# A change to a kernel

A Trainium2 kernel in raw Bass. Each change is traced through the code before it is run; then its result is given, and at the end why.

## The inputs

From the reference program:

~~~python
kernel_name = 'mk_gnn_resnorm_d1_gnn_r32_f2fc92'
~~~

The reference program's inputs, by name, type and shape:

~~~text
x: float32 [3125, 160]
src: int32 [103125]
dst: int32 [103125]
edge_attr_4: float32 [103125, 4]
edge_attr_64: float32 [103125, 64]
node_vec1: float32 [3125, 1]
L0_gnn_lin1_ws: float32 [64, 64]
L0_gnn_lin1_wv: float32 [32, 32]
L0_gnn_fc_w1: float32 [64, 64]
L0_gnn_fc_w2: float32 [64, 224]
L0_gnn_sc_ws: float32 [64, 96]
L0_gnn_sc_wv: float32 [32, 32]
L0_gnn_lin2_ws: float32 [96, 96]
L0_gnn_lin2_wv: float32 [128, 32]
~~~

## The kernel

This version passes the check below.

~~~python
import math
import numpy as np
import concourse.bass as bass
from concourse import mybir
from concourse.alu_op_type import AluOpType as ALU
F32 = mybir.dt.float32
F32R = mybir.dt.float32r
I32 = mybir.dt.int32
ACT = mybir.ActivationFunctionType
AX = mybir.AxisListType
P = 128
S_CH, V_CH = 64, 32
FEAT = S_CH + 3 * V_CH
HID = 64
W_COLS = 2 * S_CH + 3 * V_CH
O_S = 96
O_ALL = O_S + 3 * V_CH
COMP = 4
WINDOW = 32
PROD = 2 * S_CH + 9 * V_CH
TILES = 7
UNIT = TILES * P
STEPS = [(0, 1), (2, 3), (4, 5), (6,)]
GROUPS = [(ab, ts) for ts in STEPS for ab in (0, 1)]
NG = len(GROUPS)
ORDER = [(ab, t) for ab, ts in GROUPS for t in ts]
SLOTS = len(ORDER)
FIRST = [sum(len(ts) for _, ts in GROUPS[:g]) for g in range(NG)]
PAIR_ATTR = SLOTS * COMP
INDEX_COLS = [(FIRST[2 * q], FIRST[2 * q + 1] + len(STEPS[q])) for q in range(len(STEPS))]
HALF = FIRST[4]
HALVES = [(0, 4 * P), (4 * P, UNIT)]
C_PA = 0
C_PB = C_PA + P
C_W1 = C_PB + P
C_W2 = C_W1 + P
C_OUT = C_W2 + W_COLS
OUT_S = V_CH
OUT_V = (P, P + V_CH, 0)
TERMS = [(0, P), (OUT_S, P + V_CH), (OUT_S, P + V_CH), (0, P), (2 * V_CH, P), (2 * V_CH, P), (0, P)]
TERM_AT = [C_OUT + sum(n for _, n in TERMS[:t]) for t in range(len(TERMS))]
W_PACK = C_OUT + sum(n for _, n in TERMS)
CROSS = [(0, 2, -1, 1), (1, 0, -1, 2), (1, 2, 1, 0), (2, 0, 1, 1), (0, 1, 1, 2), (2, 1, -1, 0)]
def build(nc, xa_d, xb_d, x_d, src_d, dst_tiles_d, dst_units_d, attr_d, edges_d, node_d, weights_d, out_d, n_nodes):
    node_tiles = math.ceil((n_nodes + 1) / P)
    NN = node_tiles * P
    n_units = dst_units_d.shape[0]
    pairs = n_units // 2
    last_base = NN - WINDOW
    last_rows = n_nodes - (node_tiles - 1) * P
    max_passes = math.ceil((n_nodes + 1) / WINDOW)
    assert n_nodes <= last_base and 0 < last_rows <= P
    sb = lambda name, shape, dt=F32: nc.alloc_sbuf_tensor(name, shape, dt)
    sem = nc.alloc_semaphore
    weights = sb("weights", [P, W_PACK])
    node_attr = sb("node_attr", [P, node_tiles])
    attr = sb("attr", [P, (pairs + 1) * PAIR_ATTR])
    rel = sb("rel", [P, pairs * SLOTS])
    dst_tiles = sb("dst_tiles", [P, pairs * SLOTS], I32)
    dst_units = sb("dst_units", [n_units, UNIT], I32)
    edges = sb("edges", [P, UNIT])
    index = [sb(f"index{q}", [P, b - a], I32) for q, (a, b) in enumerate(INDEX_COLS)]
    ident = sb("ident", [P, P])
    ones = sb("ones", [P, P])
    iota = sb("iota", [P, WINDOW])
    sums_1 = sb("sums_1", [P, NN])
    sums_v = sb("sums_v", [P, 6 * NN])
    lo = sb("lo", [n_units, 1])
    hi = sb("hi", [n_units, 1])
    span = sb("span", [n_units, 1], I32)
    span_windows = sb("span_windows", [n_units, 1], I32)
    passes = sb("passes", [n_units, 1])
    diag = sb("diag", [n_units, 2 * n_units])
    unit_rows = sb("unit_rows", [P, 2 * n_units])
    pair_passes = sb("pair_passes", [P, pairs])
    total = sb("total", [P, 1])
    base_i = sb("base_i", [P, n_units], I32)
    passes_i = sb("passes_i", [P, pairs + 1], I32)
    ARENA = 2 * NN + node_tiles * FEAT
    arena = sb("arena", [P, ARENA])
    xa = arena[:, 0:NN]
    xb = arena[:, NN:2 * NN]
    h_all = arena[:, 2 * NN:].rearrange("p (i c) -> p i c", c=FEAT)
    at = [0]
    def cut(n):
        at[0] += n
        assert at[0] <= ARENA
        return arena[:, at[0] - n:at[0]]
    sums_sb = cut(2 * PROD).rearrange("p (u c) -> p u c", u=2)
    onehot = cut(SLOTS * WINDOW)
    y_at = at[0]
    gathered = cut(SLOTS * FEAT).rearrange("p (j c) -> p j c", c=FEAT)
    products = cut(NG * 2 * PROD).rearrange("p (g t c) -> p g t c", g=NG, t=2)
    y_all = arena[:, y_at:y_at + node_tiles * FEAT].rearrange("p (i c) -> p i c", c=FEAT)
    Y_FIRST = SLOTS
    selector = sb("selector", [P, SLOTS * P])
    hidden = sb("hidden", [P, UNIT])
    hidden_parts = sb("hidden_parts", [P, 2 * UNIT], F32R)
    w2_high = sb("w2_high", [P, W_COLS], F32R)
    w2_low = sb("w2_low", [P, W_COLS], F32R)
    small = sb("small", [P, 2 * O_S + 2 * FEAT + 2 * 6])
    eps = sb("eps", [P, 1])
    gate_sb = small[:, 0:2 * O_S].rearrange("p (s c) -> p s c", s=2)
    stage_y = small[:, 2 * O_S:2 * O_S + 2 * FEAT].rearrange("p (s c) -> p s c", s=2)
    bn = small[:, 2 * O_S + 2 * FEAT:].rearrange("p (s c) -> p s c", s=2)
    moments = sb("moments", [P, node_tiles * 2])
    std = sb("std", [P, node_tiles])
    banks = [nc.alloc_psum_tensor(f"bank{i}", [P, 512], F32) for i in range(8)]
    w_ps = banks[0:4]
    sums_ps = banks[4:6]
    turned_ps = banks[6]
    hidden_ps = banks[7]
    turned = turned_ps[:, :]
    last_turned_ps = hidden_ps
    out_ps = banks[0:6]
    table = nc.dram_tensor("h_table", [NN, FEAT], F32, kind="Internal").ap()
    X_SPLIT = (0, 4, 10, 17, node_tiles)
    TABLE_SPLIT = (0, 11, 21, node_tiles)
    WEIGHT_SPLIT = (0, C_W1, C_OUT, W_PACK)
    NORM_SPLIT = (0, 9, node_tiles - 8, node_tiles)
    s_weights = [sem(f"{what}_weights_loaded") for what in ("projection", "mlp", "output")]
    s_nodes = sem("node_attr_loaded")
    s_x = [sem(f"x_loaded{i}") for i in range(len(X_SPLIT) - 1)]
    s_dstu = sem("dst_units_loaded")
    s_dstt = sem("dst_tiles_loaded")
    s_attr = sem("attr_loaded")
    s_ones = sem("ones_made")
    s_const = sem("constants_made")
    s_const_step = sem("constant_steps")
    s_lin1 = sem("lin1_scaled")
    s_out_w = sem("output_weights_scaled")
    s_xb_zero = sem("x_b_rows_zeroed")
    s_h_mm = sem("h_multiplied")
    s_h_sb = sem("h_scaled")
    s_table = sem("table_stored")
    s_diag = sem("unit_diagonals_made")
    s_rows = sem("unit_rows_multiplied")
    s_ctl = sem("loop_counts_ready")
    s_chain = sem("vector_step_done")
    s_rel = sem("window_moved")
    s_edges = [sem(f"edges_half{i}_loaded") for i in range(2)]
    s_index = [sem(f"index{q}_loaded") for q in range(len(INDEX_COLS))]
    s_gather = [sem(f"tile{j}_gathered") for j in range(SLOTS)]
    s_slot = sem("gather_slots_free")
    s_hid_mm = sem("hidden_multiplied")
    s_hid = sem("hidden_high_part_ready")
    s_split = sem("hidden_low_part_ready")
    s_w2 = sem("w2_split")
    s_w = sem("mlp_weights_ready")
    s_prod = sem("products_ready")
    s_onehot = sem("onehot_ready")
    s_sel = sem("selector_ready")
    s_agg = sem("group_summed")
    s_copied = [sem("sums_a_copied"), sem("sums_b_copied")]
    s_turned = sem("sums_transposed")
    s_added = sem("sums_added")
    s_zeroed = sem("accumulators_zeroed")
    s_xsum = sem("x_placed_in_accumulators")
    s_xr = [sem("first_x_rows_loaded"), sem("last_x_rows_loaded")]
    s_fin = sem("output_multiplied")
    s_gate = sem("gate_ready")
    s_yv = sem("residual_ready")
    s_mom = sem("moments_ready")
    s_std = sem("std_ready")
    s_rstd = sem("reciprocal_of_std_ready")
    s_norm = sem("rows_normalised_by_gpsimd")
    s_norm_v = sem("rows_normalised_by_vector")
    s_out = sem("output_stored")
    def w_of(rows, col, n):
        return weights[rows[0]:rows[1], col:col + n]
    def passes_of(eng, v):
        return eng.value_load(passes_i[0:1, bass.ds(v, 1)], min_val=1, max_val=max_passes)
    def counted(eng, reg):
        return eng.snap(reg, min_val=0, max_val=pairs * max_passes)
    WARM_UP = 8
    STORE_SPLIT = (0, 9, node_tiles - 8, node_tiles - 4, node_tiles - 1)
    NORM_DVE = node_tiles - 6
    def batch_parts(a, b):
        if b < node_tiles:
            return [(P, a, b)]
        return [(P, a, b - 1), (last_rows, b - 1, b)]
    def normalise(eng, i):
        rows = last_rows if i == node_tiles - 1 else P
        y = y_all[0:rows, i, :]
        return eng.tensor_scalar(y, y, moments[0:rows, 2 * i:2 * i + 1], std[0:rows, i:i + 1],
                                 ALU.subtract, ALU.mult)
    with nc.Block() as block:
        @block.sync
        def _(sp):
            def load_weights(k):
                a, b = WEIGHT_SPLIT[k:k + 2]
                sp.dma_start(weights[:, a:b], weights_d[:, a:b]).then_inc(s_weights[k], 16)
            def load_x(k):
                a, b = (t * P for t in X_SPLIT[k:k + 2])
                sp.dma_start(xa[:, a:b], xa_d[:, a:b]).then_inc(s_x[k], 16)
                sp.dma_start(xb[3 * V_CH:P, a:b], xb_d[:, a:b]).then_inc(s_x[k], 16)
            load_weights(0)
            load_x(0)
            load_x(1)
            sp.dma_start(dst_units[:, :], dst_units_d).then_inc(s_dstu, 16)
            load_x(2)
            load_x(3)
            load_weights(1)
            sp.dma_start(dst_tiles[:, :], dst_tiles_d).then_inc(s_dstt, 16)
            load_weights(2)
            sp.dma_start(attr[:, 0:PAIR_ATTR], attr_d[:, 0:PAIR_ATTR]).then_inc(s_attr, 16)
            sp.wait_ge(s_ctl, 1)
            with sp.register("sync_iteration") as reg:
                sp.reg_mov(reg, 0)
                with sp.Fori(0, pairs) as v:
                    n = passes_of(sp, v)
                    with sp.Fori(0, n):
                        it = counted(sp, reg)
                        for half, (a, b) in enumerate(HALVES):
                            sp.wait_ge(s_hid_mm, it * 2 + (half + 1))
                            sp.dma_start(edges[:, a:b],
                                         edges_d[bass.ds(v, 1), :, a:b].rearrange("a p n -> (a p) n"))\
                              .then_inc(s_edges[half], 16)
                        for q, (a, b) in enumerate(INDEX_COLS):
                            sp.wait_ge(s_prod, it * NG + 2 * (q + 1))
                            sp.dma_start(index[q][:, :],
                                         src_d[bass.ds(v, 1), :, a:b].rearrange("a p n -> (a p) n"))\
                              .then_inc(s_index[q], 16)
                        sp.reg_add(reg, reg, 1)
                    c = bass.ds((v + 1) * PAIR_ATTR, PAIR_ATTR)
                    sp.dma_start(attr[:, c], attr_d[:, c]).then_inc(s_attr, 16)
                it = counted(sp, reg)
                for half, (a, b) in enumerate(HALVES):
                    sp.wait_ge(s_hid_mm, it * 2 + (half + 1))
                    sp.dma_start(edges[:, a:b], edges_d[pairs - 1, :, a:b]).then_inc(s_edges[half], 16)
                sp.dma_start(sums_1[S_CH:P, :], xa_d[0:S_CH, :]).then_inc(s_xsum, 16)
                for i, v_i in enumerate((xa_d[S_CH:S_CH + V_CH, :], xa_d[S_CH + V_CH:P, :], xb_d)):
                    sp.dma_start(sums_v[3 * V_CH:P, 2 * i * NN:(2 * i + 1) * NN], v_i).then_inc(s_xsum, 16)
                sp.wait_ge(s_prod, it * NG + NG)
                sp.dma_start(y_all[:, 0:Y_FIRST, :], x_d[0:Y_FIRST * P, :].rearrange("(i p) c -> p i c", p=P))\
                  .then_inc(s_xr[0], 16)
                sp.wait_ge(s_agg, it * NG + NG)
            full = node_tiles - 1
            sp.dma_start(y_all[:, Y_FIRST:full, :],
                         x_d[Y_FIRST * P:full * P, :].rearrange("(i p) c -> p i c", p=P)).then_inc(s_xr[1], 16)
            sp.dma_start(y_all[0:last_rows, full, :], x_d[full * P:n_nodes, :]).then_inc(s_xr[1], 16)
            for a, b in zip(STORE_SPLIT, STORE_SPLIT[1:]):
                sp.wait_ge(s_norm, min(b, NORM_DVE))
                if b > NORM_DVE:
                    sp.wait_ge(s_norm_v, b - NORM_DVE)
                sp.dma_start(out_d[a * P:b * P, :].rearrange("(i p) c -> p i c", p=P), y_all[:, a:b, :])\
                  .then_inc(s_out, 16)
            sp.wait_ge(s_norm_v, node_tiles - NORM_DVE)
            sp.dma_start(out_d[full * P:n_nodes, :], y_all[0:last_rows, full, :]).then_inc(s_out, 16)
            sp.wait_ge(s_out, len(STORE_SPLIT) * 16)
        @block.gpsimd
        def _(pool):
            pool.memset(ones[:, :], 1.0).then_inc(s_ones, 1)
            pool.memset(xb[0:3 * V_CH, :], 0.0).then_inc(s_xb_zero, 1)
            pool.memset(eps[:, :], 1e-5).then_inc(s_const, 1)
            pool.memset(ident[:, :], 0.0).then_inc(s_const_step, 1)
            pool.wait_ge(s_const_step, 1)
            pool.affine_select(out=ident[:, :], in_=ident[:, :], compare_op=ALU.not_equal, fill=1.0, base=0,
                               pattern=[[-1, P]], channel_multiplier=1).then_inc(s_const, 1)
            pool.iota(iota[:, :], pattern=[[1, WINDOW]], base=0, channel_multiplier=0,
                      allow_small_or_imprecise_dtypes=True).then_inc(s_const, 1)
            pool.memset(sums_v[0:3 * V_CH, :], 0.0).then_inc(s_zeroed, 1)
            pool.wait_ge(s_ctl, 1)
            with pool.register("pool_iteration") as reg:
                pool.reg_mov(reg, 0)
                with pool.Fori(0, pairs) as v:
                    n = passes_of(pool, v)
                    with pool.Fori(0, n):
                        it = counted(pool, reg)
                        for g, (ab, ts) in enumerate(GROUPS):
                            if g % 2 == 0:
                                pool.wait_ge(s_index[g // 2], it * 16 + 16)
                            pool.wait_ge(s_prod, it * NG + (g + 1))
                            pool.sem_inc(s_slot, 1)
                            for j in range(FIRST[g], FIRST[g] + len(ts)):
                                col = j - INDEX_COLS[g // 2][0]
                                pool.wait_ge(s_table, 3 * 16)
                                pool.indirect_dma_start(
                                    out=gathered[:, j, :], out_offset=None, in_=table,
                                    in_offset=bass.IndirectOffsetOnAxis(ap=index[g // 2][:, col:col + 1], axis=0))\
                                    .then_inc(s_gather[j], 16)
                        pool.reg_add(reg, reg, 1)
            for b in range(len(NORM_SPLIT) - 1):
                pool.wait_ge(s_rstd, b + 1)
                for i in range(NORM_SPLIT[b], min(NORM_SPLIT[b + 1], NORM_DVE)):
                    normalise(nc.gpsimd, i).then_inc(s_norm, 1)
        @block.scalar
        def _(act):
            act.dma_start(node_attr[:, :], node_d).then_inc(s_nodes, 16)
            act.wait_ge(s_nodes, 16)
            for i in range(node_tiles):
                act.wait_ge(s_h_mm, i + 1)
                nc.scalar.activation(h_all[:, i, :], w_ps[i % 4][:, 0:FEAT], ACT.Copy, scale=node_attr[:, i:i + 1])\
                  .then_inc(s_h_sb, 1)
                if i + 1 in TABLE_SPLIT:
                    a = TABLE_SPLIT[TABLE_SPLIT.index(i + 1) - 1]
                    act.wait_ge(s_h_sb, i + 1)
                    act.dma_start(table[a * P:(i + 1) * P, :].rearrange("(i p) c -> p i c", p=P),
                                  h_all[:, a:i + 1, :]).then_inc(s_table, 16)
            def silu(k, half, first):
                a, b = HALVES[half]
                act.wait_ge(s_hid_mm, k * 2 + (half + 3))
                if not first:
                    act.wait_ge(s_w, (k - 1) * NG + 4 * (half + 1))
                    act.wait_ge(s_split, (k - 1) * 2 + (half + 1))
                nc.scalar.activation(hidden[:, a:b], hidden_ps[:, 0:b - a], ACT.Silu, scale=1 / math.sqrt(HID))
                for u in (0, 1):
                    r = slice(u * HID, (u + 1) * HID)
                    last = nc.scalar.activation(hidden_parts[r, u * UNIT + a:u * UNIT + b], hidden_ps[r, 0:b - a],
                                                ACT.Silu, scale=1 / math.sqrt(HID))
                last.then_inc(s_hid, 1)
            silu(0, 0, True)
            silu(0, 1, True)
            act.wait_ge(s_ctl, 1)
            n_it = act.value_load(passes_i[0:1, pairs:pairs + 1], min_val=pairs, max_val=pairs * max_passes)
            with act.Fori(0, n_it) as it:
                silu(it + 1, 0, False)
                silu(it + 1, 1, False)
                for u in (0, 1):
                    act.wait_ge(s_agg, it * NG + (2 * NG - 1 + u))
                    act.wait_ge(s_turned, it * 2 + (u + 1))
                    nc.scalar.activation(sums_sb[:, u, :], sums_ps[u][:, 0:PROD], ACT.Copy)\
                      .then_inc(s_copied[u], 1)
            for i in range(node_tiles):
                rows = last_rows if i == node_tiles - 1 else P
                act.wait_ge(s_fin, i + 1)
                if i >= 2:
                    act.wait_ge(s_yv, i - 1)
                nc.scalar.activation(gate_sb[0:rows, i % 2, :], out_ps[i % len(out_ps)][0:rows, OUT_S:OUT_S + O_S],
                                     ACT.Sigmoid, scale=node_attr[0:rows, i:i + 1]).then_inc(s_gate, 1)
                if i + 1 == node_tiles or i in NORM_SPLIT[1:]:
                    b = node_tiles if i + 1 == node_tiles else i
                    a = NORM_SPLIT[NORM_SPLIT.index(b) - 1]
                    act.wait_ge(s_mom, b)
                    variance = moments[:, :].rearrange("p (i m) -> p i m", m=2)[:, :, 1]
                    for r, lo_tile, hi_tile in batch_parts(a, b):
                        last = nc.scalar.activation(std[0:r, lo_tile:hi_tile], variance[0:r, lo_tile:hi_tile],
                                                    ACT.Sqrt, bias=eps[0:r, :])
                    last.then_inc(s_std, 1)
        @block.vector
        def _(dve):
            chain = [0]
            def link(ins):
                chain[0] += 1
                ins.then_inc(s_chain, 1)
                dve.wait_ge(s_chain, chain[0])
            def scale(rows, col, n, by):
                w = w_of(rows, col, n)
                return nc.vector.tensor_scalar(w, w, by, None, ALU.mult)
            dve.sem_inc(s_prod, NG)
            dve.sem_inc(s_added, 2)
            dve.wait_ge(s_weights[0], 16)
            scale((0, S_CH), C_PA, P, 1 / math.sqrt(S_CH))
            scale((S_CH, P), C_PA, P, 1 / math.sqrt(V_CH))
            scale((3 * V_CH, P), C_PB, P, 1 / math.sqrt(V_CH)).then_inc(s_lin1, 1)
            dve.wait_ge(s_dstu, 16)
            nc.vector.tensor_reduce(lo[:, :], dst_units[:, :], AX.X, ALU.min)
            link(nc.vector.tensor_reduce(hi[:, :], dst_units[:, :], AX.X, ALU.max))
            link(nc.vector.tensor_tensor(span[:, :], hi[:, :], lo[:, :], ALU.subtract))
            link(nc.vector.tensor_scalar(span_windows[:, :], span[:, :], int(math.log2(WINDOW)), None,
                                         ALU.logical_shift_right))
            link(nc.vector.tensor_scalar(passes[:, :], span_windows[:, :], 1.0, None, ALU.add))
            dve.wait_ge(s_const, 3)
            eye = ident[0:n_units, 0:n_units]
            nc.vector.tensor_scalar(diag[:, 0:n_units], eye, lo[:, 0:1], None, ALU.mult)
            nc.vector.tensor_scalar(diag[:, n_units:], eye, passes[:, 0:1], None, ALU.mult).then_inc(s_diag, 1)
            dve.wait_ge(s_weights[1], 16)
            w2 = w_of((0, P), C_W2, W_COLS)
            link(nc.vector.tensor_copy(w2_high[:, :], w2))
            nc.vector.tensor_tensor(w2_low[:, :], w2, w2_high[:, :].bitcast(F32), ALU.subtract).then_inc(s_w2, 1)
            dve.wait_ge(s_rows, 1)
            link(nc.vector.tensor_copy(unit_rows[:, :], turned[:, 0:2 * n_units]))
            by_pair = unit_rows[:, n_units:].rearrange("p (v u) -> p v u", u=2)
            link(nc.vector.tensor_tensor(pair_passes[:, :], by_pair[:, :, 0], by_pair[:, :, 1], ALU.max))
            link(nc.vector.tensor_reduce(total[:, :], pair_passes[:, :], AX.X, ALU.add))
            nc.vector.tensor_copy(base_i[:, :], unit_rows[:, 0:n_units])
            nc.vector.tensor_copy(passes_i[:, 0:pairs], pair_passes[:, :])
            link(nc.vector.tensor_copy(passes_i[:, pairs:], total[:, :]))
            dve.sem_inc(s_ctl, 1)
            dve.wait_ge(s_dstt, 16)
            rel_v = rel[:, :].rearrange("p (v j) -> p v j", j=SLOTS)
            dst_v = dst_tiles[:, :].rearrange("p (v j) -> p v j", j=SLOTS)
            starts = unit_rows[:, 0:n_units].rearrange("p (v u) -> p v u", u=2)
            for u in (0, 1):
                quads = slice(0, 12)
                r = rel_v[:, :, quads].rearrange("p v (q u t) -> p v q u t", u=2, t=2)[:, :, :, u, :]
                d = dst_v[:, :, quads].rearrange("p v (q u t) -> p v q u t", u=2, t=2)[:, :, :, u, :]
                m = starts[:, :, u:u + 1].rearrange("p v (a b) -> p v a b", b=1).to_broadcast([P, pairs, 3, 2])
                nc.vector.tensor_tensor(r, d, m, ALU.subtract)
            link(nc.vector.tensor_tensor(rel_v[:, :, 12:14], dst_v[:, :, 12:14], starts, ALU.subtract))
            dve.sem_inc(s_rel, 1)
            dve.wait_ge(s_weights[2], 16)
            c = 1 / math.sqrt(HID) / math.sqrt(16.0)
            width = lambda a, b: sum(n for _, n in TERMS[a:b])
            scale((0, S_CH), TERM_AT[0], width(0, 1), c / math.sqrt(96.0))
            scale((S_CH, P), TERM_AT[0], width(0, 1), 1 / math.sqrt(S_CH))
            scale((0, V_CH), TERM_AT[1], width(1, 4), c / math.sqrt(128.0))
            scale((V_CH, 2 * V_CH), TERM_AT[1], width(1, 4), c / math.sqrt(96.0) / math.sqrt(3.0))
            scale((3 * V_CH, P), TERM_AT[1], width(1, 4), 1 / math.sqrt(V_CH))
            scale((0, 2 * V_CH), TERM_AT[4], width(4, 7), c / math.sqrt(128.0))
            rows = (2 * V_CH, 3 * V_CH)
            c3 = c / math.sqrt(128.0) / math.sqrt(2.0)
            for i in range(3):
                scale(rows, TERM_AT[1 + i], width(1 + i, 2 + i), CROSS[2 * i][2] * c3)
            for k in range(3):
                last = scale(rows, TERM_AT[4 + k], width(4 + k, 5 + k), CROSS[5 - 2 * k][2] * c3)
            last.then_inc(s_out_w, 1)
            nc.vector.memset(sums_1[0:S_CH, :], 0.0).then_inc(s_zeroed, 1)
            dve.wait_ge(s_h_mm, node_tiles)
            nc.vector.memset(sums_sb[:, 0, :], 0.0).then_inc(s_copied[0], 1)
            nc.vector.memset(sums_sb[:, 1, :], 0.0).then_inc(s_copied[1], 1)
            def multiply(it, g):
                ab, ts = GROUPS[g]
                n, j0 = len(ts), FIRST[g]
                w = w_ps[g % 4]
                dve.wait_ge(s_w, it * NG + (g + 1))
                dve.wait_ge(s_agg, it * NG + (g + 1))
                for k in range(n):
                    dve.wait_ge(s_gather[j0 + k], it * 16 + 16)
                wv = w[:, 0:n * W_COLS].rearrange("p (t c) -> p t c", t=n)
                es = gathered[:, j0:j0 + n, 0:S_CH].rearrange("p t (a c) -> p t a c", a=1)\
                    .to_broadcast([P, n, 2, S_CH])
                nc.vector.tensor_tensor(
                    products[:, g, 0:n, 0:2 * S_CH].rearrange("p t (a c) -> p t a c", a=2),
                    wv[:, :, 0:2 * S_CH].rearrange("p t (a c) -> p t a c", a=2), es, ALU.mult)
                for k in range(n):
                    kinds = wv[:, k, 2 * S_CH:].rearrange("p (i a c) -> p i a c", i=1, a=3)\
                        .to_broadcast([P, 3, 3, V_CH])
                    ev = gathered[:, j0 + k, S_CH:].rearrange("p (i a c) -> p i a c", i=3, a=1)\
                        .to_broadcast([P, 3, 3, V_CH])
                    last = nc.vector.tensor_tensor(
                        products[:, g, k, 2 * S_CH:].rearrange("p (i a c) -> p i a c", i=3, a=3),
                        kinds, ev, ALU.mult)
                last.then_inc(s_prod, 1)
            def split(k, half):
                a, b = HALVES[half]
                dve.wait_ge(s_hid, k * 2 + (half + 1))
                for u in (0, 1):
                    own, other = (slice(x * HID, (x + 1) * HID) for x in (u, 1 - u))
                    last = nc.vector.tensor_tensor(
                        hidden_parts[other, u * UNIT + a:u * UNIT + b], hidden[own, a:b],
                        hidden_parts[own, u * UNIT + a:u * UNIT + b].bitcast(F32), ALU.subtract)
                last.then_inc(s_split, 1)
            def hot_of(half):
                n = (HALF, SLOTS - HALF)[half]
                return n, onehot[:, half * HALF * WINDOW:(half * HALF + n) * WINDOW].rearrange("p (j n) -> p j n", n=WINDOW)
            def point(it, v, half):
                n, hot = hot_of(half)
                r = rel[:, bass.ds(v * SLOTS + half * HALF, n)].rearrange("p (j n) -> p j n", n=1)\
                    .to_broadcast([P, n, WINDOW])
                io = iota[:, :].rearrange("p (j n) -> p j n", j=1).to_broadcast([P, n, WINDOW])
                dve.wait_ge(s_rel, it + 1)
                nc.vector.tensor_tensor(hot, io, r, ALU.is_equal).then_inc(s_onehot, 1)
            def select(it, v, half):
                n, hot = hot_of(half)
                a = half * HALF
                dve.wait_ge(s_onehot, it * 2 + (half + 1))
                dve.wait_ge(s_attr, v * 16 + 16)
                dve.wait_ge(s_agg, it * NG + 4 * (half + 1))
                e = attr[:, bass.ds((v * SLOTS + a) * COMP, n * COMP)].rearrange("p (j k n) -> p j k n", k=COMP, n=1)\
                    .to_broadcast([P, n, COMP, WINDOW])
                nc.vector.tensor_tensor(
                    selector[:, a * P:(a + n) * P].rearrange("p (j k n) -> p j k n", k=COMP, n=WINDOW),
                    hot.rearrange("p j (k n) -> p j k n", k=1).to_broadcast([P, n, COMP, WINDOW]), e, ALU.mult)\
                    .then_inc(s_sel, 1)
            def add_sums(it, u, base, bank=turned_ps):
                dve.wait_ge(s_turned, it * 2 + (u + 1))
                dve.wait_ge(s_added, it * 2 + (u + 2))
                def add(tensor, r0, src0, rows, set0, set_step, n_sets, off, stride):
                    ps = bass.AP(bank, src0 * 512 + off, [[512, rows], [stride, n_sets], [1, WINDOW]])
                    acc = tensor[r0:r0 + rows, :].rearrange("p (s n) -> p s n", n=NN)\
                        [:, set0:set0 + set_step * (n_sets - 1) + 1:set_step, bass.ds(base, WINDOW)]
                    return nc.vector.tensor_tensor(acc, ps, acc, ALU.add)
                k0 = WINDOW
                add(sums_1, 0, 0, S_CH, 0, 1, 1, 0, P)
                add(sums_v, 0, S_CH, S_CH, 1, 2, 3, k0 + 2 * WINDOW, -WINDOW)
                add(sums_v, 0, 0, V_CH, 0, 2, 3, P, P)
                add(sums_v, V_CH, V_CH, V_CH, 0, 2, 3, P + k0, P + WINDOW)
                add(sums_v, 2 * V_CH, 2 * V_CH, V_CH, 0, 1, 4, P + k0 + 2 * WINDOW, 2 * WINDOW)
                add(sums_v, 2 * V_CH, 2 * V_CH, V_CH, 4, 1, 2, P + k0 + WINDOW, 2 * P).then_inc(s_added, 1)
            split(0, 0)
            dve.wait_ge(s_zeroed, 2)
            with dve.register("vector_iteration") as reg, dve.register("window_a") as window_a, \
                    dve.register("window_b") as window_b:
                windows = (window_a, window_b)
                dve.reg_mov(reg, 0)
                for w in windows:
                    dve.reg_mov(w, 0)
                at_node = lambda u: dve.snap(windows[u], min_val=0, max_val=last_base)
                def move_window(v, u, j):
                    start = dve.value_load(base_i[0:1, bass.ds(v * 2 + u, 1)], min_val=0, max_val=n_nodes)
                    dve.reg_alu(windows[u], start + j * WINDOW, last_base, ALU.min)
                with dve.Fori(0, pairs) as v:
                    n = passes_of(dve, v)
                    with dve.Fori(0, n) as j:
                        it = counted(dve, reg)
                        point(it, v, 0)
                        split(it, 1)
                        select(it, v, 0)
                        multiply(it, 0)
                        point(it, v, 1)
                        multiply(it, 1)
                        add_sums(it, 0, at_node(0))
                        multiply(it, 2)
                        move_window(v, 0, j)
                        select(it, v, 1)
                        multiply(it, 3)
                        add_sums(it, 1, at_node(1))
                        split(it + 1, 0)
                        move_window(v, 1, j)
                        multiply(it, 4)
                        multiply(it, 5)
                        r = rel[:, bass.ds(v * SLOTS, SLOTS)]
                        nc.vector.tensor_scalar(r, r, -float(WINDOW), None, ALU.add).then_inc(s_rel, 1)
                        multiply(it, 6)
                        multiply(it, 7)
                        dve.reg_add(reg, reg, 1)
                it = counted(dve, reg)
                add_sums(it, 0, at_node(0))
                add_sums(it, 1, at_node(1), last_turned_ps)
            for i in range(node_tiles):
                if i == 0:
                    dve.wait_ge(s_xr[0], 16)
                if i == Y_FIRST:
                    dve.wait_ge(s_xr[1], 32)
                rows = last_rows if i == node_tiles - 1 else P
                a = node_attr[0:rows, i:i + 1]
                o = out_ps[i % len(out_ps)]
                gate = gate_sb[0:rows, i % 2, :]
                t = stage_y[0:rows, i % 2, :]
                dve.wait_ge(s_gate, i + 1)
                nc.vector.scalar_tensor_tensor(out=t[:, 0:S_CH], in0=o[0:rows, OUT_S:OUT_S + S_CH], scalar=a,
                                               in1=gate[:, 0:S_CH], op0=ALU.mult, op1=ALU.mult)
                vectors = t[:, S_CH:].rearrange("p (d k) -> p k d", k=3)
                for k, n in ((0, 2), (2, 1)):
                    last = nc.vector.scalar_tensor_tensor(
                        out=vectors[:, k:k + n, :],
                        in0=o[0:rows, OUT_V[k]:OUT_V[k] + n * V_CH].rearrange("p (k d) -> p k d", k=n), scalar=a,
                        in1=gate[:, S_CH:].rearrange("p (k d) -> p k d", k=1).to_broadcast([rows, n, V_CH]),
                        op0=ALU.mult, op1=ALU.mult)
                link(last)
                y = y_all[0:rows, i, :]
                nc.vector.tensor_tensor(y, y, t, ALU.add).then_inc(s_yv, 1)
                dve.wait_ge(s_yv, i + 1)
                link(nc.vector.bn_stats(bn[0:rows, i % 2, :], y))
                nc.vector.bn_aggr(moments[0:rows, 2 * i:2 * i + 2], bn[0:rows, i % 2, :]).then_inc(s_mom, 1)
                if i + 1 == node_tiles or i - 1 in NORM_SPLIT[1:]:
                    b = NORM_SPLIT.index(node_tiles if i + 1 == node_tiles else i - 1)
                    dve.wait_ge(s_std, b)
                    for r, a, z in batch_parts(NORM_SPLIT[b - 1], NORM_SPLIT[b]):
                        last = nc.vector.reciprocal(std[0:r, a:z], std[0:r, a:z])
                    last.then_inc(s_rstd, 1)
                    if NORM_SPLIT[b] > NORM_DVE:
                        dve.wait_ge(s_rstd, b)
                        for j in range(NORM_DVE, NORM_SPLIT[b]):
                            normalise(nc.vector, j).then_inc(s_norm_v, 1)
        @block.tensor
        def _(pe):
            pe.sem_inc(s_agg, NG)
            pe.sem_inc(s_hid_mm, 2)
            UNIT_ROWS_AFTER = node_tiles // 2
            pe.wait_ge(s_ones, 1)
            for _ in range(WARM_UP):
                nc.tensor.matmul(turned[:, 0:P], ones[:, :], ones[:, :], start=True, stop=True)
            pe.wait_ge(s_lin1, 1)
            pe.wait_ge(s_xb_zero, 1)
            for i in range(node_tiles):
                n0 = i * P
                if i in X_SPLIT:
                    pe.wait_ge(s_x[X_SPLIT.index(i)], 32)
                if i == UNIT_ROWS_AFTER:
                    pe.wait_ge(s_diag, 1)
                    nc.tensor.matmul(turned[:, 0:2 * n_units], ones[0:n_units, :], diag[:, :], start=True,
                                     stop=True).then_inc(s_rows, 1)
                if i >= 4:
                    pe.wait_ge(s_h_sb, i - 3)
                o = w_ps[i % 4]
                nc.tensor.matmul(o[:, 0:P], xa[:, n0:n0 + P], w_of((0, P), C_PA, P),
                                 start=True, stop=False, skip_group_check=True)
                nc.tensor.matmul(o[:, FEAT - P:FEAT], xb[:, n0:n0 + P], w_of((0, P), C_PB, P),
                                 start=False, stop=True, skip_group_check=True).then_inc(s_h_mm, 1)
            def hidden_half(k, half, first=False):
                a, b = HALVES[half]
                pe.wait_ge(s_edges[half], k * 16 + 16)
                if half or not first:
                    pe.wait_ge(s_hid, k * 2 + half)
                nc.tensor.matmul(hidden_ps[:, 0:b - a], w_of((0, P), C_W1, P), edges[:, a:b], start=True, stop=True)\
                  .then_inc(s_hid_mm, 1)
            def mlp(it, g):
                ab, ts = GROUPS[g]
                pe.wait_ge(s_split, it * 2 + (1 + g // 4))
                pe.wait_ge(s_prod, it * NG + (g + 5))
                for k, t in enumerate(ts):
                    for part in (w2_high, w2_low):
                        last = nc.tensor.matmul(w_ps[g % 4][:, k * W_COLS:(k + 1) * W_COLS],
                                                hidden_parts[:, ab * UNIT + t * P:ab * UNIT + (t + 1) * P],
                                                part[:, :], start=part is w2_high, stop=part is w2_low)
                last.then_inc(s_w, 1)
            def sum_group(it, g):
                ab, ts = GROUPS[g]
                if g % 4 == 0:
                    pe.wait_ge(s_sel, it * 2 + (1 + g // 4))
                if g < 2:
                    pe.wait_ge(s_copied[ab], it + 1)
                pe.wait_ge(s_prod, it * NG + (NG + g + 1))
                for k, t in enumerate(ts):
                    j = FIRST[g] + k
                    last = nc.tensor.matmul(sums_ps[ab][:, 0:PROD], selector[:, j * P:(j + 1) * P],
                                            products[:, g, k, :], start=(t == 0), stop=(t == TILES - 1))
                last.then_inc(s_agg, 1)
            def turn(it, u, last_b=False):
                pe.wait_ge(s_copied[u], it + 1)
                if last_b:
                    pe.wait_ge(s_hid, it * 2 + 2)
                else:
                    pe.wait_ge(s_added, it * 2 + (u + 2))
                to = last_turned_ps if last_b else turned_ps
                nc.tensor.transpose(to[:, 0:P], sums_sb[:, u, 0:2 * S_CH], ident[:, :])
                for i in range(3):
                    c0 = 2 * S_CH + i * 3 * V_CH
                    last = nc.tensor.transpose(to[0:3 * V_CH, (i + 1) * P:(i + 2) * P],
                                               sums_sb[:, u, c0:c0 + 3 * V_CH], ident[:, :])
                last.then_inc(s_turned, 1)
            hidden_half(0, 0, True)
            hidden_half(0, 1, True)
            pe.wait_ge(s_w2, 1)
            for g in range(3):
                mlp(0, g)
            pe.wait_ge(s_ctl, 1)
            n_it = pe.value_load(passes_i[0:1, pairs:pairs + 1], min_val=pairs, max_val=pairs * max_passes)
            with pe.Fori(0, n_it) as it:
                mlp(it, 3)
                turn(it, 0)
                mlp(it, 4)
                sum_group(it, 0)
                mlp(it, 5)
                hidden_half(it + 1, 0)
                turn(it, 1)
                mlp(it, 6)
                sum_group(it, 1)
                sum_group(it, 2)
                sum_group(it, 3)
                mlp(it, 7)
                hidden_half(it + 1, 1)
                sum_group(it, 4)
                mlp(it + 1, 0)
                sum_group(it, 5)
                sum_group(it, 6)
                mlp(it + 1, 1)
                mlp(it + 1, 2)
                sum_group(it, 7)
            turn(n_it, 0)
            turn(n_it, 1, last_b=True)
            pe.wait_ge(s_added, n_it * 2 + 4)
            pe.wait_ge(s_out_w, 1)
            pe.wait_ge(s_xsum, 4 * 16)
            for i in range(node_tiles):
                if i >= len(out_ps):
                    pe.wait_ge(s_yv, i - len(out_ps) + 1)
                o = out_ps[i % len(out_ps)]
                n0 = i * P
                sums = [sums_1[:, n0:n0 + P]]
                for c in range(3):
                    sums.append(sums_v[:, 2 * c * NN + n0:2 * c * NN + n0 + P])
                for k in range(3):
                    m0 = (5 - 2 * k) * NN + n0
                    sums.append(sums_v[0:3 * V_CH, m0:m0 + P])
                for t, (col, width) in enumerate(TERMS):
                    last = nc.tensor.matmul(o[:, col:col + width], sums[t],
                                            w_of((0, sums[t].shape[0]), TERM_AT[t], width), start=(t == 0),
                                            stop=(t == len(TERMS) - 1), skip_group_check=True)
                last.then_inc(s_fin, 1)
def kernel(x, src, dst, edge_attr_4, edge_attr_64, node_vec1, L0_gnn_lin1_ws, L0_gnn_lin1_wv, L0_gnn_fc_w1,
           L0_gnn_fc_w2, L0_gnn_sc_ws, L0_gnn_sc_wv, L0_gnn_lin2_ws, L0_gnn_lin2_wv):
    import concourse.bacc as bacc
    from concourse.bass_utils import run_bass_kernel_spmd
    arr = lambda a: np.ascontiguousarray(a)
    x, src, dst, e4, e64, a = map(arr, (x, src, dst, edge_attr_4, edge_attr_64, node_vec1))
    w1, w2 = arr(L0_gnn_fc_w1), arr(L0_gnn_fc_w2)
    l1s, l1v, scs, scv = map(arr, (L0_gnn_lin1_ws, L0_gnn_lin1_wv, L0_gnn_sc_ws, L0_gnn_sc_wv))
    l2s, l2v = map(arr, (L0_gnn_lin2_ws, L0_gnn_lin2_wv))
    n, e = x.shape[0], src.shape[0]
    tiles = math.ceil((n + 1) / P)
    NN = tiles * P
    pairs = math.ceil(e / (2 * UNIT))
    e_pad = pairs * 2 * UNIT
    def padded(v, fill=0):
        out = np.full((e_pad,) + v.shape[1:], fill, v.dtype)
        out[:e] = v
        return out
    def by_tile(v):
        v = v.reshape((pairs, 2, TILES, P) + v.shape[1:])
        v = np.stack([v[:, ab, t] for ab, t in ORDER], axis=1)
        return np.ascontiguousarray(np.swapaxes(v, 1, 2))
    src_t = by_tile(padded(src))
    dst_p = padded(dst, n)
    dst_t = np.ascontiguousarray(by_tile(dst_p).transpose(1, 0, 2)).reshape(P, pairs * SLOTS)
    attr_t = np.ascontiguousarray(by_tile(padded(e4)).transpose(1, 0, 2, 3)).reshape(P, pairs * PAIR_ATTR)
    attr_t = np.concatenate([attr_t, np.zeros((P, PAIR_ATTR), e4.dtype)], axis=1)
    edges = np.ascontiguousarray(padded(e64).reshape(pairs, 2, UNIT, HID).transpose(0, 1, 3, 2))\
        .reshape(pairs, 2 * HID, UNIT)
    vectors = x[:, S_CH:].reshape(n, V_CH, 3).transpose(2, 1, 0)
    xa = np.zeros((P, NN), x.dtype)
    xa[:S_CH, :n] = x[:, :S_CH].T
    xa[S_CH:, :n] = vectors[:2].reshape(2 * V_CH, n)
    xb = np.zeros((V_CH, NN), x.dtype)
    xb[:, :n] = vectors[2]
    node = np.zeros((NN,), a.dtype)
    node[:n] = a[:, 0]
    node = np.ascontiguousarray(node.reshape(tiles, P).T)
    w = np.zeros((P, W_PACK), w1.dtype)
    for u in (0, 1):
        w[u * HID:(u + 1) * HID, C_W1 + u * HID:C_W1 + (u + 1) * HID] = w1
        w[u * HID:(u + 1) * HID, C_W2:C_W2 + W_COLS] = w2
    w[:S_CH, C_PA:C_PA + S_CH] = l1s
    w[S_CH:S_CH + V_CH, C_PA + S_CH:C_PA + S_CH + V_CH] = l1v
    w[S_CH + V_CH:, C_PA + S_CH + V_CH:C_PA + P] = l1v
    w[3 * V_CH:, C_PB + P - V_CH:C_PB + P] = l1v
    def place(term, row, col, block):
        c = TERM_AT[term] + col - TERMS[term][0]
        w[row:row + block.shape[0], c:c + block.shape[1]] = block
    place(0, 0, OUT_S, l2s[:S_CH])
    place(0, S_CH, OUT_S, scs)
    for i in range(3):
        place(1 + i, 0, OUT_V[i], l2v[S_CH:S_CH + V_CH])
        place(1 + i, V_CH, OUT_S, l2s[S_CH:])
        place(1 + i, 2 * V_CH, OUT_V[CROSS[2 * i][3]], l2v[S_CH + V_CH:])
        place(1 + i, 3 * V_CH, OUT_V[i], scv)
        place(4 + i, 0, OUT_V[i], l2v[:S_CH])
        place(4 + i, 2 * V_CH, OUT_V[CROSS[5 - 2 * i][3]], l2v[S_CH + V_CH:])
    arrays = {"xa": xa, "xb": xb, "x": x, "src": src_t, "dst_tiles": dst_t,
              "dst_units": dst_p.reshape(pairs * 2, UNIT), "attr": attr_t, "edges": edges, "node": node, "weights": w}
    nc = bacc.Bacc("TRN2", target_bir_lowering=False, num_devices=1)
    args = [nc.dram_tensor(f"{k}_dram", v.shape, mybir.dt.from_np(v.dtype), kind="ExternalInput").ap()
            for k, v in arrays.items()]
    out = nc.dram_tensor("out_dram", x.shape, F32, kind="ExternalOutput").ap()
    build(nc, *args, out, n)
    r = run_bass_kernel_spmd(nc, [{f"{k}_dram": v for k, v in arrays.items()}], core_ids=[0])
    return r.results[0]["out_dram"]
~~~

## The check

Each version is built for the chip and then run in the instruction-level simulator with its race detector on. The run must end, and the outputs must be finite and agree with the reference within bounds. A version can fail by a data race, a semaphore race, a deadlock, NaN or inf, wrong values, a read of memory that it has not written, or a refusal by the build. The simulator fills memory that was never written with NaN and refuses most reads of bytes that still belong to an earlier tile.

## Change 1, to the kernel above

~~~diff
--- before.py
+++ after.py
@@ -4,7 +4,6 @@
 from concourse import mybir
 from concourse.alu_op_type import AluOpType as ALU
 F32 = mybir.dt.float32
-F32R = mybir.dt.float32r
 I32 = mybir.dt.int32
 ACT = mybir.ActivationFunctionType
 AX = mybir.AxisListType
@@ -95,9 +94,6 @@
     Y_FIRST = SLOTS
     selector = sb("selector", [P, SLOTS * P])
     hidden = sb("hidden", [P, UNIT])
-    hidden_parts = sb("hidden_parts", [P, 2 * UNIT], F32R)
-    w2_high = sb("w2_high", [P, W_COLS], F32R)
-    w2_low = sb("w2_low", [P, W_COLS], F32R)
     small = sb("small", [P, 2 * O_S + 2 * FEAT + 2 * 6])
     eps = sb("eps", [P, 1])
     gate_sb = small[:, 0:2 * O_S].rearrange("p (s c) -> p s c", s=2)
@@ -143,9 +139,7 @@
     s_gather = [sem(f"tile{j}_gathered") for j in range(SLOTS)]
     s_slot = sem("gather_slots_free")
     s_hid_mm = sem("hidden_multiplied")
-    s_hid = sem("hidden_high_part_ready")
-    s_split = sem("hidden_low_part_ready")
-    s_w2 = sem("w2_split")
+    s_hid = sem("hidden_ready")
     s_w = sem("mlp_weights_ready")
     s_prod = sem("products_ready")
     s_onehot = sem("onehot_ready")
@@ -302,13 +296,8 @@
                 act.wait_ge(s_hid_mm, k * 2 + (half + 3))
                 if not first:
                     act.wait_ge(s_w, (k - 1) * NG + 4 * (half + 1))
-                    act.wait_ge(s_split, (k - 1) * 2 + (half + 1))
-                nc.scalar.activation(hidden[:, a:b], hidden_ps[:, 0:b - a], ACT.Silu, scale=1 / math.sqrt(HID))
-                for u in (0, 1):
-                    r = slice(u * HID, (u + 1) * HID)
-                    last = nc.scalar.activation(hidden_parts[r, u * UNIT + a:u * UNIT + b], hidden_ps[r, 0:b - a],
-                                                ACT.Silu, scale=1 / math.sqrt(HID))
-                last.then_inc(s_hid, 1)
+                nc.scalar.activation(hidden[:, a:b], hidden_ps[:, 0:b - a], ACT.Silu, scale=1 / math.sqrt(HID))\
+                  .then_inc(s_hid, 1)
             silu(0, 0, True)
             silu(0, 1, True)
             act.wait_ge(s_ctl, 1)
@@ -364,10 +353,6 @@
             eye = ident[0:n_units, 0:n_units]
             nc.vector.tensor_scalar(diag[:, 0:n_units], eye, lo[:, 0:1], None, ALU.mult)
             nc.vector.tensor_scalar(diag[:, n_units:], eye, passes[:, 0:1], None, ALU.mult).then_inc(s_diag, 1)
-            dve.wait_ge(s_weights[1], 16)
-            w2 = w_of((0, P), C_W2, W_COLS)
-            link(nc.vector.tensor_copy(w2_high[:, :], w2))
-            nc.vector.tensor_tensor(w2_low[:, :], w2, w2_high[:, :].bitcast(F32), ALU.subtract).then_inc(s_w2, 1)
             dve.wait_ge(s_rows, 1)
             link(nc.vector.tensor_copy(unit_rows[:, :], turned[:, 0:2 * n_units]))
             by_pair = unit_rows[:, n_units:].rearrange("p (v u) -> p v u", u=2)
@@ -432,15 +417,6 @@
                         products[:, g, k, 2 * S_CH:].rearrange("p (i a c) -> p i a c", i=3, a=3),
                         kinds, ev, ALU.mult)
                 last.then_inc(s_prod, 1)
-            def split(k, half):
-                a, b = HALVES[half]
-                dve.wait_ge(s_hid, k * 2 + (half + 1))
-                for u in (0, 1):
-                    own, other = (slice(x * HID, (x + 1) * HID) for x in (u, 1 - u))
-                    last = nc.vector.tensor_tensor(
-                        hidden_parts[other, u * UNIT + a:u * UNIT + b], hidden[own, a:b],
-                        hidden_parts[own, u * UNIT + a:u * UNIT + b].bitcast(F32), ALU.subtract)
-                last.then_inc(s_split, 1)
             def hot_of(half):
                 n = (HALF, SLOTS - HALF)[half]
                 return n, onehot[:, half * HALF * WINDOW:(half * HALF + n) * WINDOW].rearrange("p (j n) -> p j n", n=WINDOW)
@@ -478,7 +454,6 @@
                 add(sums_v, V_CH, V_CH, V_CH, 0, 2, 3, P + k0, P + WINDOW)
                 add(sums_v, 2 * V_CH, 2 * V_CH, V_CH, 0, 1, 4, P + k0 + 2 * WINDOW, 2 * WINDOW)
                 add(sums_v, 2 * V_CH, 2 * V_CH, V_CH, 4, 1, 2, P + k0 + WINDOW, 2 * P).then_inc(s_added, 1)
-            split(0, 0)
             dve.wait_ge(s_zeroed, 2)
             with dve.register("vector_iteration") as reg, dve.register("window_a") as window_a, \
                     dve.register("window_b") as window_b:
@@ -495,7 +470,6 @@
                     with dve.Fori(0, n) as j:
                         it = counted(dve, reg)
                         point(it, v, 0)
-                        split(it, 1)
                         select(it, v, 0)
                         multiply(it, 0)
                         point(it, v, 1)
@@ -506,7 +480,6 @@
                         select(it, v, 1)
                         multiply(it, 3)
                         add_sums(it, 1, at_node(1))
-                        split(it + 1, 0)
                         move_window(v, 1, j)
                         multiply(it, 4)
                         multiply(it, 5)
@@ -582,20 +555,23 @@
             def hidden_half(k, half, first=False):
                 a, b = HALVES[half]
                 pe.wait_ge(s_edges[half], k * 16 + 16)
+                if first:
+                    pe.wait_ge(s_weights[1], 16)
                 if half or not first:
                     pe.wait_ge(s_hid, k * 2 + half)
                 nc.tensor.matmul(hidden_ps[:, 0:b - a], w_of((0, P), C_W1, P), edges[:, a:b], start=True, stop=True)\
                   .then_inc(s_hid_mm, 1)
-            def mlp(it, g):
-                ab, ts = GROUPS[g]
-                pe.wait_ge(s_split, it * 2 + (1 + g // 4))
-                pe.wait_ge(s_prod, it * NG + (g + 5))
-                for k, t in enumerate(ts):
-                    for part in (w2_high, w2_low):
-                        last = nc.tensor.matmul(w_ps[g % 4][:, k * W_COLS:(k + 1) * W_COLS],
-                                                hidden_parts[:, ab * UNIT + t * P:ab * UNIT + (t + 1) * P],
-                                                part[:, :], start=part is w2_high, stop=part is w2_low)
-                last.then_inc(s_w, 1)
+            def mlp_pair(it, q):
+                pe.wait_ge(s_hid, it * 2 + (1 + q // 2))
+                pe.wait_ge(s_prod, it * NG + (2 * q + 6))
+                for k, t in enumerate(STEPS[q]):
+                    for ab in (0, 1):
+                        r = slice(ab * HID, (ab + 1) * HID)
+                        last = nc.tensor.matmul(w_ps[(2 * q + ab) % 4][:, k * W_COLS:(k + 1) * W_COLS],
+                                                hidden[r, t * P:(t + 1) * P],
+                                                w_of((r.start, r.stop), C_W2, W_COLS), start=True, stop=True)
+                        if k == len(STEPS[q]) - 1:
+                            last.then_inc(s_w, 1)
             def sum_group(it, g):
                 ab, ts = GROUPS[g]
                 if g % 4 == 0:
@@ -623,31 +599,25 @@
                 last.then_inc(s_turned, 1)
             hidden_half(0, 0, True)
             hidden_half(0, 1, True)
-            pe.wait_ge(s_w2, 1)
-            for g in range(3):
-                mlp(0, g)
+            mlp_pair(0, 0)
             pe.wait_ge(s_ctl, 1)
             n_it = pe.value_load(passes_i[0:1, pairs:pairs + 1], min_val=pairs, max_val=pairs * max_passes)
             with pe.Fori(0, n_it) as it:
-                mlp(it, 3)
+                mlp_pair(it, 1)
                 turn(it, 0)
-                mlp(it, 4)
                 sum_group(it, 0)
-                mlp(it, 5)
                 hidden_half(it + 1, 0)
+                mlp_pair(it, 2)
                 turn(it, 1)
-                mlp(it, 6)
                 sum_group(it, 1)
                 sum_group(it, 2)
                 sum_group(it, 3)
-                mlp(it, 7)
+                mlp_pair(it, 3)
                 hidden_half(it + 1, 1)
                 sum_group(it, 4)
-                mlp(it + 1, 0)
                 sum_group(it, 5)
+                mlp_pair(it + 1, 0)
                 sum_group(it, 6)
-                mlp(it + 1, 1)
-                mlp(it + 1, 2)
                 sum_group(it, 7)
             turn(n_it, 0)
             turn(n_it, 1, last_b=True)
~~~

### Trace

1. Hunks in order.
- `F32R`, `hidden_parts`, `w2_high`, `w2_low` go; `s_split` and `s_w2` go; `s_hid` is renamed only as a string.
- `silu`: one activation into `hidden`, incrementing `s_hid`; the `s_split` wait goes.
- Vector: the `w2` split with its waits on `s_weights[1]` and one link goes; `split` and its three calls go, and their `s_hid` waits with them.
- Tensor: `hidden_half` gains a first-time wait on `s_weights[1]`. `mlp` becomes `mlp_pair`, with K=64 operands, `hidden` and `weights` read directly, and banks `(2*q+ab)%4`.
- The loop order of the calls changes.

2. Names. Does any use of a removed name survive? `s_split` stood in `silu`, `split` and `mlp`; `s_w2` stood in the vector prologue and before `mlp(0, g)`. All of those lines are in the diff. The float32r tensors have no other user.

3. Operands. The stationary operand is `hidden[r, t*P:(t+1)*P]`, [64,128]; the moving one is `w_of((r.start, r.stop), C_W2, W_COLS)`, [64,224]. Both start at partition 0 or 64 and both are F32. The output is [128,224] fp32; two tiles occupy columns 0:448 of 512, inside one bank. Row 64 is a legal row start.

4. Values. Before, the high part sat in rows `own` and the low part in rows `other`, against W2 repeated in both halves. Now `hidden[ab*64:...]` meets `weights[ab*64:..., C_W2:]`. The host fills W2 for both `u`, and C_W1 is block-diagonal, so rows `ab*64..` are unit `ab`. The product is the same W, in plain fp32.

5. PSUM flags. Does `start=True` for tile k=1 spoil k=0 in the same bank? The Trainium skill's PSUM page says that the flag clears the bits over the bank and not the data, and neither tile accumulates afterwards. Both results stand.

6. Row tiles in one bank. The same page warns that two TensorE writes from different row tiles into one bank × quadrant collide. For q=0 the order is k0/ab0 bank 0, k0/ab1 bank 1, k1/ab0 bank 0, k1/ab1 bank 1. Rows 0-63 write only even banks and rows 64-127 only odd ones. The neighbours write bank 7 (`hidden_half`), bank 6 (`turn`) or banks 4 and 5 (`sum_group`). The prologue pair (0,1) is followed by (2,3). Before that, the projection's full-row writes to banks 0-3 were read by ACT before `s_hid` rose. No two row tiles meet in a bank.

7. Bank reuse against the vector reads. `s_prod` starts at 8, and `multiply(it,g)` brings it to 8+8it+g+1. Pair q overwrites the banks of groups 2q-4 and 2q-3, so it needs 8it+2q+6, which is the wait given. First trip: q=0 needs 6 and q=1 needs 8, both met by the initial 8; q=2 needs 10, after `multiply(0,1)`; q=3 needs 12, after `multiply(0,3)`. The next trip's q=0 needs 14, after `multiply(0,5)`.

8. `s_w`. On the last k, ab=0 increments and then ab=1. The engine completes matmuls in program order, so 2q+1 means bank 2q is full and 2q+2 bank 2q+1. While vector reads bank 2q, the one remaining matmul writes the other bank. q=3 has the single tile 6, and k=0 is its last. Counts per trip: 2+2+2+2=8.

9. `hidden` read after write. `silu(k,half)` makes `s_hid` 2k+half+1. Pairs 0 and 1 use tiles 0-3 = columns 0:512 and wait 2it+1; pairs 2 and 3 use tiles 4-6 and wait 2it+2. These match `HALVES`.

10. `hidden` write after read. The readers are now PE. `silu(it+1,0)` waits `s_w` ≥ 8it+4, all matmuls of pairs 0 and 1; `silu(it+1,1)` waits 8it+8. The dropped `s_split` wait guarded vector readers that are gone. The old readers of `hidden_ps` are now one activation, and `s_hid` rides on it; `hidden_half` waits 2k+half, so bank 7 is safe.

11. Weights. Vector's wait on `s_weights[1]` used to stand before `s_ctl`, and so before the edge loads. Without it, could PE read C_W1 unloaded? `hidden_half(0,0,True)` now has `pe.wait_ge(s_weights[1], 16)`, and that slice runs from C_W1 to C_OUT, so it covers C_W2 too. Vector's later scales touch only C_OUT onward, after `s_weights[2]`.

12. The waits lost from vector: `s_hid` also told vector that ACT was past `h_scaled`. The arena overlaps: `products` may lie over `h_all`, and `gathered` over `xa`/`xb`. `multiply` waits `s_gather`, and each gather follows `pool.wait_ge(s_table, 3 * 16)`, so `h_all` is fully read first. `sums_sb` and `onehot` lie in the first 1280 columns, over `xa`, and are written after `dve.wait_ge(s_h_mm, node_tiles)`. Closed by those waits.

13. Projection banks against `mlp_pair(0,0)`: ACT waits `s_h_sb` for all tiles at the last table store before `silu(0,0)`. `s_hid` ≥ 1 therefore carries the completion of those reads to PE.

14. Deadlock, first trip. `mlp_pair(0,1)`: `s_hid` 1, `s_prod` 8, met. `turn(0,0)`: copied 1, added 2, met. `sum_group(0,0)` needs `select` and `multiply(0,0)`, which need `s_w` 1. `hidden_half(1,0)` needs `s_hid` 2, from `silu(0,1)`, and edges of trip 1; SP issues those after index waits up to `s_prod` 8 and `s_hid_mm` 3. All are met. `mlp_pair(0,2)` needs `multiply(0,1)`, with `s_w` 2, no later PE work. `turn(0,1)` needs `add_sums(0,0)`, which needs `turn(0,0)`. `sum_group(0,3)` needs `multiply(0,3)`, `s_w` 4, met by pair 1. Pair 3 needs the same. `hidden_half(1,1)` needs `silu(1,0)`, with `s_w` 4 and `s_hid_mm` 5. `sum_group(0,5)` needs `multiply(0,5)`, `s_w` 6 from pair 2. `mlp_pair(1,0)` needs `s_hid` 3 and `s_prod` 14, both already produced. Groups 6 and 7 need `s_w` 7 and 8 from pair 3.

15. Middle trip. `mlp_pair(it,1)` needs 8it+8, after `multiply(it-1,7)`, which needs `s_w` 8it and `s_agg` 8it; all precede on PE. `silu(it+1,0)` follows ACT's copies of trip it-1, which need `s_agg` 8it+8, `sum_group(it-1,7)`, and `turn(it-1,1)`; both earlier.

16. Last trip. `hidden_half(n_it, ·)` uses SP's extra edge loads. `mlp_pair(n_it,0)` leaves banks 0 and 1 full with no reader; the output matmuls overwrite them with `start=(t == 0)` after `s_added`. The last turn into bank 7 waits `s_hid` 2n_it+2, after `silu(n_it,1)`.

17. Weighing. No fault was found. The riskiest access is PE reading `hidden` while ACT refills it, closed by `act.wait_ge(s_w, (k - 1) * NG + 4 * (half + 1))`; next are the two row tiles, closed by bank parity. The version is expected to pass; the residual risk is a builder rule on 64-row fp32 tiles.

Verdict before the run: it passes the check (chance of passing: 91 in 100).

### Result

The version failed with a semaphore race.

~~~text
SemaphoreRace: DVE (I-1735) waits for semaphore $110 attr_loaded >= 16, which can be met by SP (I-65) (incremented it to 16) and also by SP (I-156) (incremented it to 32): on hardware the wait may pass after either.
~~~

## Trying a fix

DVE (I-1735) is a `select` at `v` = 0, waiting for `attr_loaded` >= 16. SP (I-65) is the load before `s_ctl`; SP (I-156) is the load ending the first pair, raising the count to 32. When that pair has one pass, likely here, SP's waits there, `s_hid_mm` 1 and 2 and `s_prod` 2 to 8, are met by the initial increments, so I-156 follows neither I-65's completion nor DVE's wait. Deleting `split(0, 0)` and `split(it, 1)` removed the `s_hid` waits that held DVE back behind edges, PE and ACT. One repair is to order each attr increment after the previous one. A wait on SP before the loop's load does so for every `v`, both `select` calls included.

~~~diff
--- before.py
+++ after.py
@@ -217,4 +217,5 @@
                               .then_inc(s_index[q], 16)
                         sp.reg_add(reg, reg, 1)
+                    sp.wait_ge(s_attr, v * 16 + 16)
                     c = bass.ds((v + 1) * PAIR_ATTR, PAIR_ATTR)
                     sp.dma_start(attr[:, c], attr_d[:, c]).then_inc(s_attr, 16)
~~~

SP now sees 16(v+1) on `s_attr` before it issues the load that raises it to 16(v+2), so every uncounted increment follows the counted ones. SP's own wait cannot race, since every later increment is issued behind it. No count changes, and the awaited load is already in flight, so no deadlock arises. The edge, index and gather semaphores already wait for their consumers. What remains is a fault that the early stop hid, perhaps in the 64-row matmuls. Chance of passing: 86 in 100.

The patched version passed the check.

The run confirms that the reported race is gone and that nothing else it checks fails; the patched version was not run on a chip. The patch cures the fault: each attr load is issued after its predecessor landed. It gives up the overlap of two such loads, and SP's following edge loads stand behind the wait. A wait there for the pair's last `s_sel` would serve too, so the wait on `s_attr` is not the only repair. Numbering and pass count were guessed at.

## Why change 1 failed

When two DMAs in flight share a semaphore, a wait for less than their total does not show that the first has landed: the Trainium skill's DMA page says that early engine completions of the second can fill the count before the first has landed. A chip can meet this: `select` may read `attr` before its data has landed. Before the change no wait ordered the load that ends a one-pass first pair after its predecessor or after `select`'s wait either; but the lost `s_hid` waits put `select` behind the edges load that SP issues after that predecessor.

The trace in hindsight. Step 11 notes that the removed vector wait "used to stand before `s_ctl`, and so before the edge loads", then asks only whether PE could read unloaded weights. It never asks what else SP issues once `s_ctl` rises. Step 12, on "the waits lost from vector", considers only `s_hid` and the arena.

Step 14 came nearest: it runs SP's first trip and finds its waits met, but goes straight to the edges of trip 1. It passes over the `attr` load that stands between trips when a pair ends. No step visits `s_attr`, so step 17's expectation of a pass, with only a builder rule as residual risk, was wrong.

The printed code showed the hazard: with it=0 the thresholds are at most 2 and 8, equal to the initial increments, and `passes_of` allows `min_val=1`.

To carry over. When a change removes waits ahead of a start signal such as `s_ctl`, or ahead of a wait on a DMA count, check every queue that they held back: for each wait that counts only some of the DMAs on a shared semaphore, find what orders every later one after the completion of the counted ones or after that wait, or what else puts the waiter behind that completion, using the smallest loop count and discounting waits met by initial increments.
